# A change to a kernel

A Trainium2 kernel in raw Bass. Each change is traced through the code before it is run; then its result is given, and at the end why.

## The inputs

The reference program's inputs, by name, type and shape:

~~~text
x: float32 [1250, 768]
src: int32 [20000]
dst: int32 [20000]
edge_type_8: int32 [20000]
edge_weight: float32 [20000]
L0_gnn_W1: float32 [768, 2048]
L0_gnn_att_src1: float32 [4, 512]
L0_gnn_att_dst1: float32 [4, 512]
L0_gnn_b1: float32 [2048]
L0_gnn_W2: float32 [2048, 768]
L0_gnn_att_src2: float32 [1, 768]
L0_gnn_att_dst2: float32 [1, 768]
L0_gnn_b2: float32 [768]
L1_gnn_W1: float32 [8, 768, 768]
L1_gnn_root1: float32 [768, 768]
L1_gnn_b1: float32 [768]
L1_gnn_W2: float32 [8, 768, 768]
L1_gnn_root2: float32 [768, 768]
L1_gnn_b2: float32 [768]
L2_gnn_Wd: float32 [768, 24]
L2_gnn_bd: float32 [24]
L2_gnn_Wu: float32 [24, 768]
L2_gnn_bu: float32 [768]
L2_gnn_W1: float32 [768, 256]
L2_gnn_b1: float32 [256]
L2_gnn_W2: float32 [256, 768]
L2_gnn_b2: float32 [768]
L3_gnn_W: float32 [64, 64]
L3_gnn_attn_l: float32 [1, 12, 64]
L3_gnn_attn_r: float32 [1, 12, 64]
L3_gnn_W_res: float32 [64, 64]
~~~

## The kernel

This version passes the check below. Parts that the changes do not touch are left out, as marked.

~~~python
from contextlib import ExitStack
import concourse.bass as bass
from concourse import mybir
F32 = mybir.dt.float32
F32R = mybir.dt.float32r
BF16 = mybir.dt.bfloat16
F16 = mybir.dt.float16
I32 = mybir.dt.int32
ALU = mybir.AluOpType
ACT = mybir.ActivationFunctionType
AX_X = mybir.AxisListType.X
P = 125
NEVER = 30000.0
class Chain:
    def __init__(self, eng, done):
        self.eng, self.done, self.base, self.k = eng, done, 0, 0
    def mark(self, ins):
        ins.then_inc(self.done, 1)
        self.k += 1
    def wait(self):
        self.eng.wait_ge(self.done, self.base + self.k)
    def __call__(self, ins):
        self.mark(ins)
        self.wait()
    def loop(self, i, per):
        self.before = self.base + self.k
        self.base, self.k = self.before + i * per, 0
    def end(self, trips, per):
        assert self.k == per, f"{self.k} signals an iteration, not {per}"
        self.base, self.k = self.before + trips * per, 0
def build(nc, a, out):
    N, D = a["x"].shape
    E, = a["src"].shape
    NT = N // P
    KD = D // 128
    HD = D // 2
# ... lines 37 to 40 left out
    R = a["L1_gnn_W1"].shape[0]
# ... lines 42 to 44 left out
    assert TAIL and GT * NG <= EP
    CW = [417, 417, 416]
    CO = [0, 417, 834]
    H0, C0 = a["L0_gnn_att_src1"].shape
    KC0 = C0 // 128
    _, H3, C3 = a["L3_gnn_attn_l"].shape
# ... lines 51 to 57 left out
    ABSENT = -1e30
# ... lines 59 to 62 left out
    with ExitStack() as ctx:
        def sb(name, shape, dt=F32):
            return ctx.enter_context(nc.sbuf_tensor(name, shape, dt))
        def sem(name):
            return ctx.enter_context(nc.semaphore(name))
        def dram(name, shape, dt=F32):
            return nc.dram_tensor(name, shape, dt).ap()
        bank = [ctx.enter_context(nc.psum_tensor(f"bank{i}", [128, 512], F32)) for i in range(8)]
        ident = sb("ident", [128, 128])
# ... lines 72 to 84 left out
        degree = sb("degree", [P, NT, 16])
# ... lines 86 to 90 left out
        node = N // P * D
        fixed = 2 * node + KD * N
        REST = 26300
        XW = -(-KD * N // 16) * 16
        def placed(name, at, *shape, dt=F32R):
# ... lines 96 to 98 left out
            assert at % 16 == 0
            with nc.sbuf_tensor(name + "_before", [128, at], F32), nc.sbuf_tensor(name, [128, n], dt) as t:
# ... lines 101 to 103 left out
        xT_hi = placed("xT_hi", 2 * node, KD, N)
        xT_lo = placed("xT_lo", 2 * node + XW, KD, N)
        w_at = 2 * (node + XW)
        HW = KD * HD
# ... lines 108 to 110 left out
        arena = sb("arena", [128, fixed + REST])
        def cut(at, *shape, dt=F32, parts=128):
            n = 1
            for k in shape:
                n *= k
            if dt in (BF16, F16):
                n //= 2
            v = arena[0:parts, at:at + n]
            if dt != F32:
                v = v.bitcast(dt)
            names = "abcd"[:len(shape)]
            if len(shape) > 1:
                v = v.rearrange(f"p ({' '.join(names)}) -> p {' '.join(names)}", **dict(zip(names, shape)))
            return v
        node_a = cut(0, NT, D, parts=P)
        node_b = cut(node, NT, D, parts=P)
        xT = cut(2 * node, KD, N)
        rest = fixed
        lncount = cut(rest, NT, N, parts=P)
        at = rest + NT * N
        raw = cut(at, 4, 2, 128, dt=I32)
        rows = cut(at + 1024, 4, 2, 128)
        dst_low = cut(at + 2048, 2, 128)
        diags = cut(at + 2304, 4, 128)
        iota_half = cut(at + 2816, N, dt=F16)
        at += 2816 + N
        span = cut(at, 4)
        touch = cut(at + 4, 4, ET, parts=NT)
        reach = cut(at + 4 + 4 * ET, 8, parts=NT)
        tri = cut(at + 12 + 4 * ET, NT + 1, parts=NT)
        ew_parts = cut(at + 24 + 4 * ET, 3, EP + EP % 2, dt=BF16)
        at += 24 + 4 * ET + 2 * EP
        hot_dst = cut(at, GT, P + 1, dt=BF16)[:, :, 0:P]
        hot_src = cut(at + GT * (P + 1) // 2 + 1, GT, N, dt=BF16)
        feat = cut(at + GT * (P + 1) // 2 + 1 + GT * N // 2, GT, 16, dt=BF16)
        at = rest + NT * N
        score = cut(at, 2, N, parts=P)
        turned_score = cut(at + 2 * N, 2, NT, P, parts=P)
        w_in = cut(at + 4 * N, KD, C0)
        w_out = cut(at + 4 * N + KD * C0, KC0, D)
# ... lines 151 to 156 stand in the diff
        hidden = cut(node + NT * C0, 2, C0, parts=P)
        att_rows = cut(node + NT * C0 + 2 * C0, 2, C0, parts=P)
        b1_row = cut(node + NT * C0 + 4 * C0, C0, parts=P)
        wide_rows = cut(rest + NT * N + 4 * N, 2, D, parts=P)
        b2_row = cut(rest + NT * N + 4 * N + 2 * D, D, parts=P)
        x_slot = cut(rest + NT * N + 4 * N + 3 * D, 2, D, parts=P)
        res3 = cut(rest + NT * N, NT, D, parts=P)
        score3 = cut(2 * node, 4, N, parts=P)
        turned3 = cut(2 * node + 4 * N, 2, NT, P, parts=P)
        assert 6 * N <= KD * N
        al3 = cut(rest + NT * N + node, 2, NT, H3, parts=P)
        att3 = cut(rest + NT * N + node + 2 * NT * H3, 2, D, parts=P)
# ... lines 169 to 175 stand in the diff
        s_row_low = iota_row[0:P, :]
        mx = sb("mx", [P, 4])
        neg_mx = sb("neg_mx", [P, 4])
        den = sb("den", [P, 4])
        rden = sb("rden", [P, 4])
        al_s = sb("al_s", [P, NT])
        al_d = sb("al_d", [P, NT])
        gathered = cut(w_at, GT, D)
        pick = cut(w_at + GT * D, GT, P + 3)[:, :, 0:P]
        y_stage = cut(w_at + 6 * HW, 4, HD, parts=P)
        bias_row = cut(w_at + 6 * HW + 4 * HD, D, parts=P)
        assert w_at + 6 * HW + 4 * HD + D <= rest + REST
        wd = cut(rest, KD, BOT)
        wu = cut(rest + 256, D, parts=BOT)
        bd_col = cut(rest + 256 + D, 1, parts=BOT)
        bu_row = cut(rest + 260 + D, D, parts=P)
        tT = cut(rest + 260 + 2 * D, N, parts=BOT)
        gw1 = cut(rest + 260 + 2 * D + N, KD, G2)
        gb1_row = cut(rest + 260 + 2 * D + N + KD * G2, G2, parts=P)
        gcn_at = rest + 260 + 2 * D + N + KD * G2 + G2
        assert gcn_at <= w_at and GT * (D + 128) <= 6 * HW
        gw2 = cut(rest, KG2, D)
        zT = cut(rest + KG2 * D, KG2, N)
        gb2_row = cut(rest + KG2 * D + KG2 * N, D, parts=P)
        at = w_at + 6 * HW
# ... lines 201 to 207 stand in the diff
        consts = sem("consts")
        phase_end, gate = sem("phase_end"), sem("gate")
        loaded = sem("loaded")
        dve_step = sem("dve_step")
        rows_ready, diag_ready, spans_spread = sem("rows_ready"), sem("diag_ready"), sem("spans_spread")
        reach_ready, table_made, table_ready = sem("reach_ready"), sem("table_made"), sem("table_ready")
        edges_turned, edges_taken = sem("edges_turned"), sem("edges_taken")
# ... lines 215 to 221 stand in the diff
        score_turned, turned_taken = sem("score_turned"), sem("turned_taken")
        agg_made, agg_taken = sem("agg_made"), sem("agg_taken")
        elu_in, elu_exp, hidden_ready = sem("elu_in"), sem("elu_exp"), sem("hidden_ready")
        hidden_turned, hT_ready, part_made, part_taken = sem("hidden_turned"), sem("hT_ready"), sem("part_made"), sem("part_taken")
        h_made, h_ready = sem("h_made"), sem("h_ready")
        diag_made, s_spread, s_row_ready = sem("diag_made"), sem("s_spread"), sem("s_row_ready")
# ... lines 228 to 233 stand in the diff
        att_loaded, b1_loaded = sem("att_loaded"), sem("b1_loaded")
        x_loaded = [sem(f"x_loaded{i}") for i in range(2)]
        x_used = sem("x_used")
        bulk_loaded = sem("bulk_loaded")
        raw_loaded = [sem(f"raw_loaded{i}") for i in range(2)]
# ... lines 239 to 244 left out
        sum_made, sum_taken = sem("sum_made"), sem("sum_taken")
# ... lines 246 to 255 left out
        def next_phase(eng):
            n = phases[eng] = phases.get(eng, 0) + 1
            eng.drain().then_inc(phase_end, 1)
            eng.wait_ge(phase_end, 5 * n)
# ... lines 260 to 264 left out
        def tick(name, by=1):
            counts[name] = counts.get(name, 0) + by
            return counts[name]
        PIECES = [(k, c) for k in range(KD) for c in range(3)]
        def pe_turn(pe, name, src, kd):
            for k in range(kd):
                for c, (t0, nt) in enumerate(PARTS):
                    q = tick(name) - 1
                    if q >= 6:
                        pe.wait_ge(piece_taken, q - 5)
                    for t in range(nt):
                        ins = pe.transpose(bank[q % 6][:, t * P:(t + 1) * P], src[:, t0 + t, k * 128:(k + 1) * 128], ident[0:P, 0:P])
                    ins.then_inc(piece_made, 1)
        def act_turn(act, name, dst, kd, done=None):
            for k in range(kd):
                for c, (t0, nt) in enumerate(PARTS):
                    q = tick(name) - 1
                    act.wait_ge(piece_made, q + 1)
                    act.copy(dst[:, k, t0 * P:(t0 + nt) * P], bank[q % 6][:, 0:nt * P]).then_inc(done or piece_taken, 1)
# ... lines 284 to 290 left out
        def dve_norm(dve, chain, t, to):
            for d in range(NT):
                for h in range(2):
                    chain.mark(dve.bn_stats(stats[:, d, h], t[:, d, h * HD:(h + 1) * HD]))
            chain.wait()
            for d in range(NT):
                chain.mark(dve.bn_aggr(moments[:, d], stats[:, d].rearrange("p a b -> p (a b)")))
            chain.wait()
            dve.tensor_scalar(rstd[:], moments[:, :, 1], EPS, None, op0=ALU.add).then_inc(sqrt_in, 1)
            dve.wait_ge(sqrt_done, tick("sqrt_dve"))
            chain(dve.reciprocal(rstd[:], rstd[:]))
            for d in range(NT):
                dve.tensor_scalar(to[:, d], t[:, d], moments[:, d, 0:1], rstd[:, d:d + 1], op0=ALU.subtract, op1=ALU.mult).then_inc(ln_done, 1)
        def act_sqrt(act, name, v):
            act.wait_ge(sqrt_in, tick(name))
            act.activation(v, v, ACT.Sqrt).then_inc(sqrt_done, 1)
        def act_units(act, uh, sc, tsc, elu):
            for s in range(0, NT + 3):
# ... lines 309 to 312 left out
                if elu and 0 <= s - 3:
# ... lines 314 to 319 left out
                    act.copy(hT[:, d % 2].rearrange("p k n -> p (k n)"), bank[5][:, 0:KC0 * P]).then_inc(hT_ready, 1)
        def pe_units(pe, uh, sc, tsc, banks, feats, elu):
            for s in range(0, NT + 2):
# ... lines 323 to 326 left out
                if elu and 0 <= s - 2:
# ... lines 328 to 330 left out
                    for k in range(KC0):
                        ins = pe.transpose(bank[5][:, k * P:(k + 1) * P], hidden[:, d % 2, k * 128:(k + 1) * 128], ident[0:P, 0:P])
# ... lines 333 to 335 left out
                    for g in range(2):
                        for k in range(KC0):
                            ins = pe.matmul(bank[6 + g][0:P, 0:HD], hT[:, d % 2, k], w_out[:, k, g * HD:(g + 1) * HD],
                                            start=(k == 0), stop=(k == KC0 - 1))
                    ins.then_inc(part_made, 1)
        def dve_units(dve, chain, uh, sc, srow, leave, late, part):
            dve.wait_ge(s_row_ready, uh + 1)
            for s in range(-1, NT + 3):
                if s + 1 < NT:
                    d = s + 1
                    dve_unit_mask(dve, chain, uh * NT + d, 2, d, sc[:, d % 2], lncount[:, d], srow, s_row_low, al_d[:, d:d + 1])
                if 0 <= s - 2 < NT:
                    leave(uh * NT + (s - 2), s - 2)
                if late and 0 <= s - 2 < NT:
# ... lines 350 to 367 stand in the diff
        def dve_unit_mask(dve, chain, u, lag, d, sc, mask, srow, low, ald, between=None):
            dve.wait_ge(score_turned, piece(u - lag, 2))
            chain.mark(dve.scalar_tensor_tensor(sc, srow, ald, low, op0=ALU.add, op1=ALU.max))
            then = between() if between else None
            chain.wait()
# ... lines 373 to 375 left out
            chain(dve.tensor_tensor_reduce(out=sc, in0=sc, in1=mask, scale=1.0, scalar=FLOOR,
                                           op0=ALU.add, op1=ALU.max, accum_out=mx[:, d % 4:d % 4 + 1]))
            dve.tensor_scalar(neg_mx[:, d % 4:d % 4 + 1], mx[:, d % 4:d % 4 + 1], -1.0, None, op0=ALU.mult).then_inc(score_masked, 1)
        def pe_unit_turn(pe, u, sc):
            pe.wait_ge(weight_made, unit(u))
            for c, (t0, nt) in enumerate(PARTS):
                pe.wait_ge(turned_taken, piece(u - 1, c))
                for t in range(nt):
                    ins = pe.transpose(bank[c][0:P, t * P:(t + 1) * P], sc[:, (t0 + t) * P:(t0 + t + 1) * P], ident[0:P, 0:P])
                ins.then_inc(score_turned, 1)
        def act_unit_take(act, u, tsc):
            act.wait_ge(agg_made, unit(u - 2))
            for c, (t0, nt) in enumerate(PARTS):
                act.wait_ge(score_turned, piece(u, c))
                act.copy(tsc[:, t0:t0 + nt], bank[c][0:P, 0:nt * P].rearrange("p (t n) -> p t n", n=P)).then_inc(turned_taken, 1)
# ... lines 391 to 399 left out
        def dve_unit_rden(dve, chain, u, d):
            dve.wait_ge(agg_made, unit(u))
            q = slice(d % 4, d % 4 + 1)
            chain(dve.tensor_scalar(rden[:, q], den[:, q], TINY, None, op0=ALU.add))
            chain(dve.reciprocal(rden[:, q], rden[:, q]))
            return rden[:, q]
        def dve_diag(dve, v, ring, sd, als):
            dve.wait_ge(s_spread, unit(v - ring))
            dve.tensor_scalar(sd, ident[0:P, 0:P], als, None, op0=ALU.mult).then_inc(diag_made, 1)
# ... lines 409 to 411 left out
        def act_spread(act, v, c, b0, srow, low):
# ... lines 413 to 415 left out
            act.copy(srow[:, w], bank[b0 + c][0:P, 0:nt * P])
# ... lines 417 to 444 left out
        def sum_dve(dve, p, idx, weight, take):
            past = done_before(dve, p)
            dve.wait_ge(iota_ready, 1)
            for d in range(NT):
                first, end = run_of(dve, d)
                shift = dve.value_load(table[0:1, NT + 1 + d:NT + 2 + d], min_val=-NT * NG * GT, max_val=ET)
                with dve.Fori(first, end) as j:
                    tile = nc.s_assert_within(j * GT + shift, 0, ET - 1)
                    for k in range(GT):
                        t = tile + k
                        dve.wait_ge(slot_used[k], j + past + 1)
# ... lines 456 to 464 stand in the diff
            pe.wait_ge(iota_ready, 1)
            for d in range(NT):
                first, end = run_of(pe, d)
                acc = bank[2 * (d % 2):2 * (d % 2) + 2]
                q = tick("sum_pe")
                if q > 2:
                    pe.wait_ge(sum_taken, q - 2)
# ... lines 472 to 482 left out
                ins.then_inc(sum_made, 1)
        block = ctx.enter_context(nc.Block())
        @block.sync
        def _(sp):
            for s in y_stored:
                sp.sem_inc(s, 16)
            sp.dma_start(node_a, a["x"].rearrange("(n p) d -> p n d", p=P)).then_inc(bulk_loaded, 16)
            sp.wait_ge(rows_ready, 1)
            for i, v in enumerate([a["dst"], a["src"], a["edge_type_8"], a["edge_weight"]]):
                to = raw[:, i] if i < 3 else rows[:, i]
# ... lines 493 to 503 stand in the diff
                sp.dma_start(w_in, a["L0_gnn_W1"].rearrange("(k p) c -> p k c", p=128)[:, :, bass.ds(h * C0, C0)]).then_inc(w_in_loaded, 16)
                sp.wait_ge(agg_taken, unit(h * NT - 1))
                sp.dma_start(att_rows[:, 0], spread(a["L0_gnn_att_src1"][bass.ds(h, 1), :].rearrange("o c -> (o c)"), P)).then_inc(att_loaded, 16)
                sp.dma_start(att_rows[:, 1], spread(a["L0_gnn_att_dst1"][bass.ds(h, 1), :].rearrange("o c -> (o c)"), P)).then_inc(att_loaded, 16)
                sp.dma_start(b1_row, spread(a["L0_gnn_b1"][bass.ds(h * C0, C0)], P)).then_inc(b1_loaded, 16)
                sp.wait_ge(part_made, unit(h * NT - 1))
                sp.dma_start(w_out, a["L0_gnn_W2"][bass.ds(h * C0, C0), :].rearrange("(k p) c -> p k c", p=128)).then_inc(w_out_loaded, 16)
            next_phase(sp)
# ... lines 512 to 518 left out
            next_phase(sp)
            for c in range(2):
# ... lines 521 to 526 left out
                next_phase(sp)
            for v, t in ((wd, a["L2_gnn_Wd"].rearrange("(k p) c -> p k c", p=128)), (wu, a["L2_gnn_Wu"]),
                         (bd_col, a["L2_gnn_bd"].rearrange("(p o) -> p o", o=1)), (bu_row, spread(a["L2_gnn_bu"], P)),
                         (gw1, a["L2_gnn_W1"].rearrange("(k p) c -> p k c", p=128)), (gb1_row, spread(a["L2_gnn_b1"], P))):
                sp.dma_start(v, t).then_inc(bulk_loaded, 16)
            for c in range(2):
                sp.wait_ge(xs_ready, c + 1)
                sp.dma_start(xs_d.rearrange("(n p) c -> p n c", p=P), xs).then_inc(xs_stored, 16)
            next_phase(sp)
# ... lines 536 to 548 stand in the diff
                sp.dma_start(out[d * P:(d + 1) * P, :], node_b[:, d]).then_inc(stored[d % 2], 16)
            for i in range(2):
                sp.wait_ge(stored[i], 16 * NT // 2)
        @block.gpsimd
        def _(pool):
            pool.memset(ident[:], 0.0).then_inc(consts, 1)
            pool.memset(ones[:], 1.0).then_inc(consts, 1)
            pool.memset(zeros[:], 0.0).then_inc(consts, 1)
            pool.memset(tri, 0.0).then_inc(consts, 1)
            pool.wait_ge(consts, 4)
            pool.affine_select(out=ident[:], in_=ident[:], compare_op=ALU.not_equal, fill=1.0, base=0,
                               pattern=[[-1, 128]], channel_multiplier=1).then_inc(consts, 1)
            pool.affine_select(out=tri, in_=tri, compare_op=ALU.is_ge, fill=1.0, base=0,
# ... lines 562 to 568 stand in the diff
                pool.tensor_copy(idx_slot[:], idx_cnt[:, bass.ds(g * GT, GT)]).then_inc(pool_step, 1)
                pool.wait_ge(pool_step, g * 2 + 1)
                settle(pool)
                for k in range(GT):
                    pool.indirect_dma_start(w_slot[:, k:k + 1], None, inv_d,
# ... lines 574 to 577 left out
            next_phase(pool)
            next_phase(pool)
            pool.iota(iota_row[:], pattern=[[1, N]], base=0, channel_multiplier=0, allow_small_or_imprecise_dtypes=True).then_inc(iota_ready, 1)
            for c in range(2):
# ... lines 582 to 593 left out
                sum_pool(pool, c, y_d, D)
                next_phase(pool)
# ... lines 596 to 598 left out
            next_phase(pool)
            next_phase(pool)
            pool.memset(w3, 0.0).then_inc(w3_cleared, 1)
            next_phase(pool)
        @block.scalar
        def _(act):
            for s in (prod_taken, weight_made, hT_ready):
# ... lines 606 to 620 stand in the diff
            act_s_row(act, H0, s_row)
            act_units(act, H0, score, turned_score, False)
            act_sqrt(act, "sqrt_act", rstd[:])
            next_phase(act)
            for c in range(2):
                act_turn(act, "turn_act", xT_hi, KD, piece_high)
                for h in range(2):
                    for n in range(NT):
                        act.wait_ge(prod_made, unit((c * (R + 1) * 2 + h) * NT + n))
                        act.copy(node_a[:, n, h * HD:(h + 1) * HD], bank[(h * NT + n) % 4][0:P, 0:HD]).then_inc(prod_taken, 1)
                with act.Fori(0, R) as r:
                    for h in range(2):
                        for n in range(NT):
# ... lines 634 to 636 left out
                            act.copy(y_stage[:, i], bank[i][0:P, 0:HD]).then_inc(prod_taken, 1)
                if c == 1:
                    act_sqrt(act, "sqrt_act", rstd[:])
                next_phase(act)
            act_turn(act, "turn_act", xT, KD)
            act.wait_ge(bulk_loaded, 16 * 7)
            for c, (t0, nt) in enumerate(PARTS):
                act.wait_ge(t_made, c + 1)
                act.activation(tT[:, t0 * P:(t0 + nt) * P], bank[6][0:BOT, 0:nt * P], ACT.Relu, bias=bd_col).then_inc(t_taken, 1)
            act_turn(act, "turn_act", xT, KD)
            next_phase(act)
# ... lines 648 to 654 stand in the diff
            for n in range(NT):
                for g in range(3):
                    q = 3 * n + g
                    act.wait_ge(f_made, q + 1)
                    act.copy(res3[:, n, g * 256:(g + 1) * 256].rearrange("p (c f) -> p c f", c=2),
                             bank[q % 6][0:P, :].rearrange("p (c i f) -> p c i f", c=2, i=2)[:, :, 1]).then_inc(r_taken, 1)
            next_phase(act)
# ... lines 662 to 683 left out
            with act.Fori(0, H3 // 2 - 1) as i:
                act_pair(i, False)
            act_pair(H3 // 2 - 1, True)
            act_sqrt(act, "sqrt_act", rstd[:])
        @block.tensor
        def _(pe):
# ... lines 690 to 703 left out
            pe.matmul(bank[7][0:1, 449 + NT:449 + 2 * NT], reach[:, 2:3], ident[0:NT, 0:NT], start=True, stop=True).then_inc(table_made, 1)
            for i in range(4):
                pe.matmul(bank[i][:, 0:128], rows[:, i, 0, :], ident[:], start=True, stop=True)
                ins = pe.matmul(bank[i][:, 128:ET], rows[0:ROWS1, i, 1, :], ident[0:ROWS1, 0:ROWS1], start=True, stop=True)
            ins.then_inc(edges_turned, 1)
            pe.wait_ge(edges_taken, 1)
            pe.wait_ge(bulk_loaded, 16)
            pe_turn(pe, "turn_pe", node_a, KD)
            pe.wait_ge(piece_taken, counts["turn_pe"])
            pe.wait_ge(table_ready, 1)
            for d in range(NT):
                first, end = run_of(pe, d)
# ... lines 716 to 722 stand in the diff
                    for k in range(GT):
                        pe.wait_ge(hot_ready[k], j + 1)
                        for c in range(3):
                            pe.matmul(acc[c][0:P, 0:CW[c]], hot_dst[:, k], hot_src[:, k, CO[c]:CO[c] + CW[c]], start=False, stop=False)
                        ins = pe.matmul(acc[3][0:P, 0:16], hot_dst[:, k], feat[:, k], start=False, stop=False)
# ... lines 728 to 730 left out
                ins.then_inc(tile_counted, 1)
            next_phase(pe)
            with pe.Fori(0, H0) as h:
# ... lines 734 to 745 left out
                pe_units(pe, h, score, turned_score, lambda d: [3 + d % 2], lambda t: [h_head[:, t]], True)
            next_phase(pe)
            pe_s_row(pe, H0, s_diag)
            pe_units(pe, H0, score, turned_score, lambda d: [3 + 2 * (d % 2), 4 + 2 * (d % 2)],
                     lambda t: [node_a[:, t, 0:HD], node_a[:, t, HD:D]], False)
            next_phase(pe)
            for c in range(2):
# ... lines 753 to 771 left out
                sum_pe(pe, c, D)
                next_phase(pe)
            pe_turn(pe, "turn_pe", node_b, KD)
            pe.wait_ge(piece_taken, counts["turn_pe"])
            pe.wait_ge(bulk_loaded, 16 * 7)
# ... lines 777 to 800 left out
            next_phase(pe)
            pe_turn(pe, "turn_pe", agg2, KG2)
            pe.wait_ge(piece_taken, counts["turn_pe"])
            pe.wait_ge(bulk_loaded, 16 * 9)
            for n in range(NT):
                if n >= 2:
                    pe.wait_ge(mm_taken, 2 * NT + n - 1)
                for h in range(2):
                    for k in range(KG2):
                        ins = pe.matmul(bank[2 * (n % 2) + h][0:P, 0:HD], zT[:, k, n * P:(n + 1) * P], gw2[:, k, h * HD:(h + 1) * HD],
                                        start=(k == 0), stop=(k == KG2 - 1))
# ... lines 812 to 818 stand in the diff
            pe.wait_ge(w3T_ready, 1)
            pe.wait_ge(piece_taken, counts["turn_pe"])
            for n in range(NT):
                for g in range(3):
                    q = 3 * n + g
# ... lines 824 to 830 left out
            next_phase(pe)
# ... lines 832 to 846 left out
            with pe.Fori(0, H3 // 2 - 1) as i:
                pe_pair(i, False)
            pe_pair(H3 // 2 - 1, True)
        @block.vector
        def _(dve):
            chain = Chain(dve, dve_step)
            for s in (w_ready, score_masked, agg_taken, hidden_ready, part_taken):
                dve.sem_inc(s, PRE)
            chain.mark(dve.memset(raw[:, 0], int(NEVER)))
            chain.mark(dve.memset(raw[:, 1:3], 0))
            chain.mark(dve.memset(rows[:, 3], 0.0))
            chain.mark(dve.memset(edge[:, DST, ET:EP], NEVER))
            chain.mark(dve.memset(edge[:, SRC:EW + 1, ET:EP], 0.0))
            chain.mark(dve.memset(edge[:, REL_W], 0.0))
            chain.wait()
            dve.memset(feat, 0.0).then_inc(rows_ready, 1)
            dve.wait_ge(consts, 8)
            chain.mark(dve.tensor_copy(iota_half, iota_row[:]))
# ... lines 865 to 867 left out
            chain.mark(dve.tensor_reduce(span[:, 0:2], rows[:, 0], axis=AX_X, op=ALU.min))
            chain(dve.scalar_tensor_tensor(dst_low, rows[:, 0], NEVER, rows[:, 0], op0=ALU.is_lt, op1=ALU.mult))
            chain(dve.tensor_reduce(span[:, 2:4], dst_low, axis=AX_X, op=ALU.max))
            for i in range(4):
                ins = dve.tensor_scalar(diags[:, i], ident[:], span[:, i:i + 1], None, op0=ALU.mult)
            ins.then_inc(diag_ready, 1)
            dve.wait_ge(spans_spread, 1)
            chain.mark(dve.tensor_scalar(touch[:, 0], bank[7][0:NT, 0:ET], tile_start[0:NT], float(P), op0=ALU.subtract, op1=ALU.is_lt))
            chain(dve.tensor_scalar(touch[:, 1], bank[7][0:NT, 256:256 + ET], tile_start[0:NT], None, op0=ALU.is_ge))
            chain(dve.tensor_tensor(touch[:, 2], touch[:, 0], touch[:, 1], op=ALU.mult))
            chain.mark(dve.scalar_tensor_tensor(touch[:, 0], iota_row[0:NT, 0:ET], 1.0, touch[:, 2], op0=ALU.add, op1=ALU.mult))
            chain(dve.tensor_scalar(touch[:, 3], iota_row[0:NT, 0:ET], -1.0, float(ET), op0=ALU.mult, op1=ALU.add))
            chain.mark(dve.tensor_tensor(touch[:, 1], touch[:, 3], touch[:, 2], op=ALU.mult))
            chain(dve.tensor_reduce(reach[:, 0:1], touch[:, 0], axis=AX_X, op=ALU.max))
            chain(dve.tensor_reduce(reach[:, 1:2], touch[:, 1], axis=AX_X, op=ALU.max))
            chain(dve.tensor_scalar(reach[:, 5:6], reach[:, 1:2], 1.0, -1.0, op0=ALU.max, op1=ALU.mult))
            chain(dve.tensor_scalar(reach[:, 2:3], reach[:, 5:6], float(ET), None, op0=ALU.add))
            chain(dve.tensor_tensor(reach[:, 3:4], reach[:, 0:1], reach[:, 2:3], op=ALU.subtract))
            chain(dve.tensor_scalar(reach[:, 6:7], reach[:, 3:4], 1.0, None, op0=ALU.max))
            chain(dve.tensor_scalar(touch[:, 3, 0:NG], iota_row[0:NT, 0:NG], float(GT), reach[:, 6:7], op0=ALU.mult, op1=ALU.is_lt))
            dve.tensor_reduce(reach[:, 4:5], touch[:, 3, 0:NG], axis=AX_X, op=ALU.add).then_inc(reach_ready, 1)
            dve.wait_ge(table_made, 1)
            chain(dve.tensor_copy(diags[0:1, 0, 0:2 * NT + 1], bank[7][0:1, 448:448 + 2 * NT + 1]))
            chain.mark(dve.tensor_copy(table[:, 0:NT + 1], diags[0:1, 0, 0:NT + 1]))
            chain(dve.scalar_tensor_tensor(diags[0:1, 1, 0:NT], diags[0:1, 0, 0:NT], -float(GT), diags[0:1, 0, NT + 1:2 * NT + 1], op0=ALU.mult, op1=ALU.add))
            dve.tensor_copy(table[:, NT + 1:], diags[0:1, 1, 0:NT]).then_inc(table_ready, 1)
            dve.wait_ge(edges_turned, 1)
            for i in range(4):
                chain.mark(dve.tensor_copy(edge[:, i, 0:ET], bank[i][:, 0:ET]))
            chain.wait()
            chain(dve.scalar_tensor_tensor(edge[:, TMP], edge[:, TYP], float(N), edge[:, SRC], op0=ALU.mult, op1=ALU.add))
            chain.mark(dve.tensor_copy(idx_y[:], edge[:, TMP]))
            chain(dve.tensor_copy(idx_src[:], edge[:, SRC]))
            chain(dve.tensor_scalar(edge[:, TMP], edge[:, DST], float(N - 1), float(R), op0=ALU.min, op1=ALU.mult))
            chain(dve.tensor_tensor(edge[:, TMP], edge[:, TMP], edge[:, TYP], op=ALU.add))
            chain.mark(dve.tensor_copy(idx_cnt[:], edge[:, TMP]))
# ... lines 904 to 908 left out
            dve.drain().then_inc(edges_taken, 1)
            dve.wait_ge(table_ready, 1)
            for d in range(NT):
                first, end = run_of(dve, d)
                shift = dve.value_load(table[0:1, NT + 1 + d:NT + 2 + d], min_val=-NT * NG * GT, max_val=ET)
                with dve.Fori(first, end) as j:
                    tile = nc.s_assert_within(j * GT + shift, 0, ET - 1)
                    for k in range(GT):
                        t = tile + k
                        dve.wait_ge(hot_used[k], j + 1)
                        dve.tensor_scalar(hot_dst[:, k], iota_row[:, d * P:(d + 1) * P], edge[:, DST, bass.ds(t, 1)], None, op0=ALU.is_equal)
                        dve.tensor_scalar(hot_src[:, k], iota_half, edge[:, SRC, bass.ds(t, 1)], None, op0=ALU.is_equal)
# ... lines 921 to 946 stand in the diff
                dve.wait_ge(att_loaded, (h + 1) * 32)
                dve.wait_ge(b1_loaded, (h + 1) * 16)
                for n in range(NT):
                    dve.wait_ge(h_ready, h * NT + (n + 1))
                    for i, al in enumerate((al_s, al_d)):
                        chain(dve.tensor_tensor_reduce(out=hidden[:, i], in0=h_head[:, n], in1=att_rows[:, i], scale=1.0, scalar=0.0,
                                                       op0=ALU.mult, op1=ALU.add, accum_out=al[:, n:n + 1]))
                chain(dve.tensor_scalar(al_d[:], al_d[:], 1.0 - SLOPE, None, op0=ALU.mult))
                dve_s_row(dve, h, s_diag)
                def leave_a(u, d):
# ... lines 957 to 959 left out
                    chain(dve.scalar_tensor_tensor(hidden[:, d % 2], b, r, b1_row, op0=ALU.mult, op1=ALU.add))
                    dve.tensor_scalar(b, hidden[:, d % 2], 0.0, None, op0=ALU.min).then_inc(elu_in, 1)
                def elu_a(u, d):
                    dve.wait_ge(elu_exp, u + 1)
                    chain(dve.scalar_tensor_tensor(hidden[:, d % 2], bank[3 + d % 2][0:P, 0:C0], -1.0, hidden[:, d % 2], op0=ALU.add, op1=ALU.max))
                    settle(dve)
                    dve.drain().then_inc(hidden_ready, 1)
                    dve.drain().then_inc(agg_taken, 1)
                def part_a(u, d):
                    dve.wait_ge(part_made, unit(u))
                    for g in range(2):
# ... lines 971 to 976 stand in the diff
            dve.wait_ge(att_loaded, (H0 + 1) * 32)
            dve.wait_ge(b1_loaded, (H0 + 1) * 16)
            for n in range(NT):
                for i, al in enumerate((al_s, al_d)):
                    chain(dve.tensor_tensor_reduce(out=node_b[:, i], in0=node_a[:, n], in1=wide_rows[:, i], scale=1.0, scalar=0.0,
                                                   op0=ALU.mult, op1=ALU.add, accum_out=al[:, n:n + 1]))
            chain(dve.tensor_scalar(al_d[:], al_d[:], 1.0 - SLOPE, None, op0=ALU.mult))
            dve_s_row(dve, H0, s_diag)
            def leave_b(u, d):
                r = dve_unit_rden(dve, chain, u, d)
                for g in range(2):
                    v = slice(g * HD, (g + 1) * HD)
                    chain.mark(dve.scalar_tensor_tensor(node_b[:, d, v], bank[3 + 2 * (d % 2) + g][0:P, 0:HD], r, b2_row[:, v], op0=ALU.mult, op1=ALU.add))
                chain.wait()
                settle(dve)
                dve.drain().then_inc(agg_taken, 1)
                dve.wait_ge(x_loaded[d % 2], 16 * (d // 2 + 1))
                dve.tensor_tensor(node_b[:, d], node_b[:, d], x_slot[:, d % 2], op=ALU.add).then_inc(x_used, 1)
            dve_units(dve, chain, H0, score, s_row, leave_b, None, None)
            dve.wait_ge(x_used, NT)
            dve_norm(dve, chain, node_b, node_b)
            next_phase(dve)
            for c in range(2):
# ... lines 1000 to 1020 left out
                def take(d):
                    chain(dve.tensor_tensor(node_a[:, d], node_a[:, d], bias_row, op=ALU.add))
                    for g in range(2):
                        v = node_a[:, d, g * HD:(g + 1) * HD]
                        chain.mark(dve.tensor_tensor(v, v, bank[2 * (d % 2) + g][0:P, 0:HD], op=ALU.add))
                    chain.wait()
                    if c == 0:
                        return dve.tensor_scalar(node_a[:, d], node_a[:, d], 0.0, None, op0=ALU.max)
                    return dve.tensor_tensor(node_b[:, d], node_b[:, d], node_a[:, d], op=ALU.add)
                sum_dve(dve, c, idx_y, REL_W, take)
                if c == 1:
                    dve.wait_ge(sum_taken, 2 * NT)
                    dve_norm(dve, chain, node_b, node_b)
                next_phase(dve)
            dve.wait_ge(bulk_loaded, 16 * 7)
            for n in range(NT):
                dve.wait_ge(mm_made, n + 1)
                for g in range(2):
                    v = slice(g * HD, (g + 1) * HD)
                    chain.mark(dve.tensor_tensor(node_a[:, n, v], bank[2 * (n % 2) + g][0:P, 0:HD], bu_row[:, v], op=ALU.add))
                chain.wait()
                dve.tensor_tensor(node_a[:, n], node_a[:, n], node_b[:, n], op=ALU.add).then_inc(mm_taken, 1)
            for n in range(NT):
                dve.wait_ge(mm_made, NT + n + 1)
                dve.tensor_scalar(xs[:, n], bank[6 + n % 2][0:P, 0:G2], dinv[:, n:n + 1], None, op0=ALU.mult).then_inc(mm_taken, 1)
            dve.drain().then_inc(xs_ready, 1)
            def take_1(d):
                chain(dve.tensor_tensor(agg2[:, d], bank[2 * (d % 2)][0:P, 0:G2], xs[:, d], op=ALU.add))
                chain(dve.scalar_tensor_tensor(agg2[:, d], agg2[:, d], dinv[:, d:d + 1], gb1_row, op0=ALU.mult, op1=ALU.add))
                return dve.tensor_scalar(xs[:, d], agg2[:, d], 0.0, dinv[:, d:d + 1], op0=ALU.max, op1=ALU.mult)
            def take_2(d):
                chain(dve.tensor_tensor(agg2[:, d], bank[2 * (d % 2)][0:P, 0:G2], xs[:, d], op=ALU.add))
                return dve.tensor_scalar(agg2[:, d], agg2[:, d], dinv[:, d:d + 1], None, op0=ALU.mult)
            sum_dve(dve, 2, idx_src, EW, take_1)
            dve.drain().then_inc(xs_ready, 1)
            sum_dve(dve, 3, idx_src, EW, take_2)
            next_phase(dve)
            dve.wait_ge(bulk_loaded, 16 * 9)
            for n in range(NT):
                dve.wait_ge(mm_made, 2 * NT + n + 1)
                for g in range(2):
                    v = slice(g * HD, (g + 1) * HD)
                    chain.mark(dve.tensor_tensor(node_a[:, n, v], bank[2 * (n % 2) + g][0:P, 0:HD], gb2_row[:, v], op=ALU.add))
                chain.wait()
                dve.tensor_tensor(node_b[:, n], node_b[:, n], node_a[:, n], op=ALU.add).then_inc(mm_taken, 1)
# ... lines 1066 to 1073 stand in the diff
                    dve.wait_ge(f_made, q + 1)
                    dve.wait_ge(r_taken, q + 1)
                    dve.tensor_copy(node_a[:, n, g * 256:(g + 1) * 256].rearrange("p (c f) -> p c f", c=2),
                                    bank[q % 6][0:P, :].rearrange("p (c i f) -> p c i f", c=2, i=2)[:, :, 0]).then_inc(f_taken, 1)
                dve.wait_ge(f_taken, 3 * (n + 1))
                for i in range(2):
# ... lines 1080 to 1085 stand in the diff
            def mask_3(v, m, h, between=None):
                d = m % NT
                if d == 0:
                    dve.wait_ge(s_row_ready, h + (H0 + 2))
                q = (m // NT) % 2
                dve_unit_mask(dve, chain, v, 4, m, score3[:, m % 4], lncount[:, d], s_row3[:, q], s_low3[:, q],
                              al3[:, 1, d, bass.ds(h, 1)], between)
            def rden_3(v, k):
                dve.wait_ge(weight_made, unit(v))
                r = rden[:, k % 4:k % 4 + 1]
                chain.mark(dve.tensor_scalar(r, den[:, k % 4:k % 4 + 1], TINY, None, op0=ALU.max))
                return lambda: chain.mark(dve.reciprocal(r, r))
# ... lines 1098 to 1102 left out
            def dve_pair(i, last):
                for k in range(PAIR):
# ... lines 1105 to 1114 left out
                    else:
                        then = between()
                        if then:
                            chain.wait()
                            then()
                            chain.wait()
                    dve.wait_ge(agg_made, unit(u + k))
                    v = res3[:, d, bass.ds((i * 2 + q) * C3, C3)]
                    dve.scalar_tensor_tensor(v, bank[3 + k % 2][0:P, 0:C3], rden[:, k % 4:k % 4 + 1], v, op0=ALU.mult, op1=ALU.add).then_inc(agg_taken, 1)
            with dve.Fori(0, H3 // 2 - 1) as i:
                chain.loop(i, 4 * PAIR)
                dve_pair(i, False)
                chain.end(H3 // 2 - 1, 4 * PAIR)
            dve_pair(H3 // 2 - 1, True)
            dve.wait_ge(agg_taken, unit((H0 + 1 + H3) * NT - 1))
            for d in range(NT):
                chain.mark(dve.scalar_tensor_tensor(node_b[:, d], res3[:, d], 0.0, node_b[:, d], op0=ALU.max, op1=ALU.add))
            chain.wait()
# ... lines 1133 to 1152 left out
~~~

## The check

Each version is built for the chip and then run in the instruction-level simulator with its race detector on. The run must end, and the outputs must be finite and agree with the reference within bounds. A version can fail by a data race, a semaphore race, a deadlock, NaN or inf, wrong values, a read of memory that it has not written, or a refusal by the build. The simulator fills memory that was never written with NaN and refuses most reads of bytes that still belong to an earlier tile.

## Change 1, to the kernel above

~~~diff
--- before.py
+++ after.py
@@ -151,6 +151,10 @@
         hT = cut(at + 4 * N + 2 * KD * C0, 2, KC0, P)
         at += 4 * N + 2 * KD * C0 + 2 * KC0 * P
         s_row = cut(at, N, parts=P)
+        ln_row = cut(at - N, N, parts=P)
+        ln_own = cut(at, P, parts=P)
+        absent = cut(at + P, P, parts=P)
+        assert 2 * KC0 * P + 2 * P >= N
         s_diag = cut(at + N, 2, P + 3, parts=P)[:, :, 0:P]
         assert at + N + 256 <= rest + REST, at + N + 256 - rest
         h_head = cut(node, NT, C0, parts=P)
@@ -169,7 +173,6 @@
         w3 = cut(rest + NT * N + node + 2 * NT * H3 + 2 * D, 2, 128)
         w3T = cut(rest + NT * N + node + 2 * NT * H3 + 2 * D + 256, 2, 128)
         scratch3 = cut(rest + NT * N + node + 2 * NT * H3 + 2 * D + 512, D, parts=P)
-        ln_tmp3 = cut(rest + NT * N + node + 2 * NT * H3 + 3 * D + 512, 2, N, parts=P)
         s_row3 = cut(rest + NT * N + node + 2 * NT * H3, 2, N, parts=P)
         s_low3 = cut(rest + NT * N + node + 2 * NT * H3 + 2 * N, 2, N, parts=P)
         s_diag3 = cut(rest + NT * N + node + 2 * NT * H3 + 4 * N, 4, P + 3, parts=P)[:, :, 0:P]
@@ -201,7 +204,7 @@
         xs = cut(at, NT, G2, parts=P)
         assert at + NT * G2 <= rest + REST, at + NT * G2 - rest
         agg2 = cut(2 * node, NT, G2, parts=P)
-        count_d = dram("count_d", [N, N])
+        mask_d = dram("mask_d", [N, N])
         inv_d = dram("inv_d", [N * R, 1])
         y_d = dram("y_d", [R * N, D])
         xs_d = dram("xs_d", [N, G2])
@@ -215,7 +218,7 @@
         hot_ready = [sem(f"hot_ready{i}") for i in range(GT)]
         hot_used = [sem(f"hot_used{i}") for i in range(GT)]
         tile_counted, tile_taken = sem("tile_counted"), sem("tile_taken")
-        count_stored, inv_ready, inv_stored = sem("count_stored"), sem("inv_ready"), sem("inv_stored")
+        inv_ready, inv_stored = sem("inv_ready"), sem("inv_stored")
         pool_step, w_landed = sem("pool_step"), sem("w_landed")
         piece_made, piece_taken = sem("piece_made"), sem("piece_taken")
         score_masked, weight_made = sem("score_masked"), sem("weight_made")
@@ -228,6 +231,7 @@
         w3_cleared, w3_turned, w3T_ready = sem("w3_cleared"), sem("w3_turned"), sem("w3T_ready")
         iota_ready, bias_loaded = sem("iota_ready"), sem("bias_loaded")
         acc_cleared, ln_in, ln_out = sem("acc_cleared"), sem("ln_in"), sem("ln_out")
+        mask_step, mask_stored, mask_loaded = sem("mask_step"), sem("mask_stored"), sem("mask_loaded")
         f_made, f_taken, r_taken = sem("f_made"), sem("f_taken"), sem("r_taken")
         t_made, t_taken = sem("t_made"), sem("t_taken")
         w_in_loaded, w_out_loaded = sem("w_in_loaded"), sem("w_out_loaded")
@@ -350,18 +354,6 @@
                     late(uh * NT + (s - 2), s - 2)
                 if part and 0 <= s - 3:
                     part(uh * NT + (s - 3), s - 3)
-        def act_ln(act, which, tmp):
-            for d in range(NT):
-                act.wait_ge(ln_in, which * NT + d + 1)
-                act.activation(tmp[:, d % 2], tmp[:, d % 2], ACT.Ln).then_inc(ln_out, 1)
-        def dve_ln(dve, chain, which, tmp):
-            for d in range(NT + 1):
-                if d < NT:
-                    chain(dve.tensor_scalar(tmp[:, d % 2], lncount[:, d], 1.0, None, op0=ALU.max))
-                    dve.tensor_scalar(lncount[:, d], lncount[:, d], 0.5, ABSENT, op0=ALU.is_lt, op1=ALU.mult).then_inc(ln_in, 1)
-                if d:
-                    dve.wait_ge(ln_out, which * NT + d)
-                    chain(dve.tensor_tensor(lncount[:, d - 1], lncount[:, d - 1], tmp[:, (d - 1) % 2], op=ALU.add))
         def act_unit_exp(act, u, d, sc):
             act.wait_ge(score_masked, unit(u))
             act.activation(sc, sc, ACT.Exp, bias=neg_mx[:, d % 4:d % 4 + 1], accum_out=den[:, d % 4:d % 4 + 1]).then_inc(weight_made, 1)
@@ -456,9 +448,11 @@
                         dve.tensor_copy(idx_slot[:, k:k + 1], idx[:, bass.ds(t, 1)])
                         dve.tensor_scalar(pick[:, k], iota_row[:, d * P:(d + 1) * P], edge[:, DST, bass.ds(t, 1)],
                                           edge[:, weight, bass.ds(t, 1)], op0=ALU.is_equal, op1=ALU.mult).then_inc(pick_ready[k], 1)
-                q = tick("sum_dve")
-                dve.wait_ge(sum_made, q)
-                take(d).then_inc(sum_taken, 1)
+                if d:
+                    dve.wait_ge(sum_made, p * NT + d)
+                    take(d - 1).then_inc(sum_taken, 1)
+            dve.wait_ge(sum_made, (p + 1) * NT)
+            take(NT - 1).then_inc(sum_taken, 1)
         def sum_pe(pe, p, width):
             halves = [(h * HD, HD) for h in range(2)] if width == D else [(0, width)]
             past = done_before(pe, p)
@@ -493,11 +487,8 @@
                 sp.dma_start(to[0:128, 0, :], v[0:128 * 128].rearrange("(t e) -> t e", e=128)).then_inc(loaded, 16)
                 sp.dma_start(to[0:FULL - 128, 1, :], v[128 * 128:FULL * 128].rearrange("(t e) -> t e", e=128)).then_inc(loaded, 16)
                 sp.dma_start(to[FULL - 128:FULL - 127, 1, 0:TAIL], v[FULL * 128:E].rearrange("(t e) -> t e", e=TAIL)).then_inc(loaded, 16)
-            sp.wait_ge(tile_taken, NT)
-            sp.dma_start(count_d.rearrange("(n p) s -> p n s", p=P), lncount).then_inc(count_stored, 16)
             sp.wait_ge(inv_ready, 1)
             sp.dma_start(inv_d.rearrange("(n p r) o -> p n (r o)", p=P, r=R), inv_count[:]).then_inc(inv_stored, 16)
-            sp.wait_ge(count_stored, 16)
             next_phase(sp)
             with sp.Fori(0, H0) as h:
                 sp.wait_ge(h_made, unit(h * NT - 1))
@@ -536,13 +527,13 @@
             sp.dma_start(gw2, a["L2_gnn_W2"].rearrange("(k p) c -> p k c", p=128)).then_inc(bulk_loaded, 16)
             sp.dma_start(gb2_row, spread(a["L2_gnn_b2"], P)).then_inc(bulk_loaded, 16)
             next_phase(sp)
-            sp.dma_start(lncount, count_d.rearrange("(n p) s -> p n s", p=P)).then_inc(bulk_loaded, 16)
             sp.dma_start(att3[:, 0], spread(a["L3_gnn_attn_l"][0].rearrange("h c -> (h c)"), P)).then_inc(bulk_loaded, 16)
             sp.dma_start(att3[:, 1], spread(a["L3_gnn_attn_r"][0].rearrange("h c -> (h c)"), P)).then_inc(bulk_loaded, 16)
             sp.wait_ge(w3_cleared, 1)
             for i, w in enumerate((a["L3_gnn_W"], a["L3_gnn_W_res"])):
                 for q in range(2):
                     sp.dma_start(w3[q * C3:(q + 1) * C3, i, q * C3:(q + 1) * C3], w).then_inc(bulk_loaded, 16)
+            sp.dma_start(lncount, mask_d.rearrange("(n p) s -> p n s", p=P)).then_inc(mask_loaded, 16)
             next_phase(sp)
             for d in range(NT):
                 sp.wait_ge(ln_done, 3 * NT + d + 1)
@@ -562,7 +553,22 @@
                                pattern=[[-1, NT + 1]], channel_multiplier=1).then_inc(consts, 1)
             pool.iota(iota_row[:], pattern=[[1, N]], base=0, channel_multiplier=0, allow_small_or_imprecise_dtypes=True).then_inc(consts, 1)
             pool.iota(start_i, pattern=[[1, 1]], base=0, channel_multiplier=P).then_inc(consts, 1)
-            next_phase(pool)
+            chain = Chain(pool, mask_step)
+            for d in range(NT):
+                own = lncount[:, d, d * P:(d + 1) * P]
+                pool.wait_ge(tile_taken, 4 * (d + 1))
+                chain.mark(pool.tensor_scalar(ln_row, lncount[:, d], 1.0, None, op0=ALU.max))
+                chain(pool.tensor_tensor(ln_own, own, ident[0:P, 0:P], op=ALU.add))
+                chain.mark(pool.tensor_scalar(absent, ln_own, 0.5, ABSENT, op0=ALU.is_lt, op1=ALU.mult))
+                chain(pool.tensor_scalar(lncount[:, d], lncount[:, d], 0.5, ABSENT, op0=ALU.is_lt, op1=ALU.mult))
+                pool.tensor_scalar(ln_own, ln_own, 1.0, None, op0=ALU.max).then_inc(ln_in, 1)
+                if d == NT - 2:
+                    next_phase(pool)
+                pool.wait_ge(ln_out, 2 * (d + 1))
+                chain(pool.tensor_tensor(lncount[:, d], lncount[:, d], ln_row, op=ALU.add))
+                pool.dma_start(mask_d[d * P:(d + 1) * P, :], lncount[:, d]).then_inc(mask_stored, 16)
+                pool.wait_ge(mask_stored, 16 * (d + 1))
+                chain(pool.tensor_tensor(own, absent, ln_own, op=ALU.add))
             pool.memset(node_a, 0.0).then_inc(acc_cleared, 1)
             pool.wait_ge(inv_stored, 16)
             with pool.Fori(0, NG) as g:
@@ -606,15 +612,27 @@
                 act.sem_inc(s, PRE)
             act.sem_inc(turned_taken, 3 * PRE)
             act_turn(act, "turn_act", xT, KD)
-            act_ln(act, 0, score)
+            def act_logs(d):
+                act.wait_ge(ln_in, d + 1)
+                act.activation(ln_row, ln_row, ACT.Ln).then_inc(ln_out, 1)
+                act.activation(ln_own, ln_own, ACT.Ln).then_inc(ln_out, 1)
+            for d in range(NT):
+                act.wait_ge(tile_counted, d + 1)
+                for c in range(3):
+                    act.copy(lncount[:, d, CO[c]:CO[c] + CW[c]], bank[4 * (d % 2) + c][0:P, 0:CW[c]]).then_inc(tile_taken, 1)
+                act.copy(degree[:, d], bank[4 * (d % 2) + 3][0:P, 0:16]).then_inc(tile_taken, 1)
+                if d:
+                    act_logs(d - 1)
             act_sqrt(act, "sqrt_act", dinv[:])
             next_phase(act)
+            act_logs(NT - 1)
             with act.Fori(0, H0) as h:
                 for n in range(NT):
                     act.wait_ge(h_made, unit(h * NT + n))
                     if n == 0:
                         act.wait_ge(agg_made, unit(h * NT - 1))
                     act.copy(h_head[:, n], bank[5 + n % 2][0:P, 0:C0]).then_inc(h_ready, 1)
+                act.wait_ge(acc_cleared, 1)
                 act_s_row(act, h, s_row)
                 act_units(act, h, score, turned_score, True)
             next_phase(act)
@@ -648,7 +666,6 @@
             act_turn(act, "turn_act", zT, KG2)
             act_sqrt(act, "sqrt_act", rstd[:])
             next_phase(act)
-            act_ln(act, 1, ln_tmp3)
             act_turn(act, "turn_act", xT, KD)
             act.wait_ge(w3_turned, 1)
             act.copy(w3T.rearrange("p a b -> p (a b)"), bank[6][:, 0:256]).then_inc(w3T_ready, 1)
@@ -716,7 +733,7 @@
                 acc = bank[4 * (d % 2):4 * (d % 2) + 4]
                 widths = CW + [16]
                 if d >= 2:
-                    pe.wait_ge(tile_taken, d - 1)
+                    pe.wait_ge(tile_taken, 4 * (d - 1))
                 for b, w in zip(acc, widths):
                     pe.matmul(b[0:P, 0:w], zeros[0:1, 0:P], iota_row[0:1, 0:w], start=True, stop=False)
                 with pe.Fori(first, end) as j:
@@ -812,7 +829,7 @@
                 ins.then_inc(mm_made, 1)
             next_phase(pe)
             pe_turn(pe, "turn_pe", node_b, KD)
-            pe.wait_ge(bulk_loaded, 16 * 16)
+            pe.wait_ge(bulk_loaded, 16 * 15)
             for i in range(2):
                 ins = pe.transpose(bank[6][:, i * 128:(i + 1) * 128], w3[:, i], ident[:])
             ins.then_inc(w3_turned, 1)
@@ -921,26 +938,15 @@
                         dve.tensor_scalar(feat[:, k, 0:R], iota_row[:, 0:R], edge[:, TYP, bass.ds(t, 1)], None, op0=ALU.is_equal)
                         ins = dve.tensor_copy(feat[:, k, R:R + 3], ew_parts[:, :, bass.ds(t, 1)].rearrange("p c o -> p (c o)"))
                         ins.then_inc(hot_ready[k], 1)
-                dve.wait_ge(tile_counted, d + 1)
-                for c in range(3):
-                    dve.tensor_copy(lncount[:, d, CO[c]:CO[c] + CW[c]], bank[4 * (d % 2) + c][0:P, 0:CW[c]])
-                chain.mark(dve.tensor_copy(degree[:, d], bank[4 * (d % 2) + 3][0:P, 0:16]))
-                chain.wait()
-                dve.drain().then_inc(tile_taken, 1)
+            dve.wait_ge(tile_taken, 4 * NT)
             chain(dve.tensor_scalar(inv_count[:], degree[:, :, 0:R], 1.0, None, op0=ALU.max))
             dve.reciprocal(inv_count[:], inv_count[:]).then_inc(inv_ready, 1)
             chain(dve.tensor_tensor(dinv[:], degree[:, :, R], degree[:, :, R + 1], op=ALU.add))
             chain(dve.scalar_tensor_tensor(dinv[:], dinv[:], 1.0, degree[:, :, R + 2], op0=ALU.add, op1=ALU.add))
-            dve.wait_ge(count_stored, 16)
-            for d in range(NT):
-                chain.mark(dve.tensor_tensor(lncount[:, d, d * P:(d + 1) * P], lncount[:, d, d * P:(d + 1) * P], ident[0:P, 0:P], op=ALU.add))
-            chain.wait()
-            dve_ln(dve, chain, 0, score)
             dve.drain().then_inc(sqrt_in, 1)
             dve.wait_ge(sqrt_done, tick("sqrt_dve"))
             chain(dve.reciprocal(dinv[:], dinv[:]))
             next_phase(dve)
-            dve.wait_ge(acc_cleared, 1)
             A_STEPS = 8 * NT + 1
             with dve.Fori(0, H0) as h:
                 chain.loop(h, A_STEPS)
@@ -971,6 +977,7 @@
                         v = node_a[:, d, g * HD:(g + 1) * HD]
                         ins = dve.tensor_tensor(v, v, bank[6 + g][0:P, 0:HD], op=ALU.add)
                     ins.then_inc(part_taken, 1)
+                dve.wait_ge(acc_cleared, 1)
                 dve_units(dve, chain, h, score, s_row, leave_a, elu_a, part_a)
                 chain.end(H0, A_STEPS)
             next_phase(dve)
@@ -1066,8 +1073,7 @@
             dve.wait_ge(mm_taken, 3 * NT)
             dve_norm(dve, chain, node_b, node_b)
             next_phase(dve)
-            dve.wait_ge(bulk_loaded, 16 * 16)
-            dve_ln(dve, chain, 1, ln_tmp3)
+            dve.wait_ge(bulk_loaded, 16 * 15)
             for n in range(NT):
                 for g in range(3):
                     q = 3 * n + g
@@ -1080,6 +1086,7 @@
                     chain(dve.tensor_tensor(scratch3, node_a[:, n], att3[:, i], op=ALU.mult))
                     chain(dve.tensor_reduce(al3[:, i, n], scratch3.rearrange("p (h c) -> p h c", c=C3), axis=AX_X, op=ALU.add))
             next_phase(dve)
+            dve.wait_ge(mask_loaded, 16)
             chain(dve.tensor_scalar(al3[:, 1], al3[:, 1], 1.0 - SLOPE, None, op0=ALU.mult))
             def diag_3(v, k, h, t):
                 dve_diag(dve, v, 4, s_diag3[:, k % 4], al3[:, 0, t, bass.ds(h, 1)])
~~~

### Trace

1. Hunks in order.
 - Layout: `ln_row` at `at - N`, `ln_own` at `at`, `absent` at `at + P`, and an assert. `ln_tmp3` is dropped.
 - DRAM and semaphores: `count_d` becomes `mask_d`, `count_stored` goes, and `mask_step, mask_stored, mask_loaded` are added.
 - `act_ln`/`dve_ln` are removed.
 - `sum_dve`: `take` runs one group late.
 - sync: the count store goes, and `lncount` is loaded from `mask_d` on `mask_loaded`.
 - gpsimd: a mask loop over `d` with `next_phase` inside at `d == NT - 2`.
 - scalar: copies of `lncount` and `degree` from PSUM, `act_logs`, and a wait on `acc_cleared`.
 - tensor: `tile_taken` waits in fours, `bulk_loaded` 16 to 15.
 - vector: evacuation removed, waits moved.

2. Sizes. `CW` gives N = 417+417+416 = 1250, P = 125, NT = 10. `res3[:, n, g * 256:(g + 1) * 256]` with three groups gives D = 768, so KD = 6 and HD = 384. `bank[5][:, 0:KC0 * P]` must fit 512 columns, so KC0 ≤ 4. The new `assert 2 * KC0 * P + 2 * P >= N` needs 250·KC0 + 250 ≥ 1250, so KC0 ≥ 4. Hence KC0 = 4 and C0 = 512. In `node_b`, `h_head`, `hidden`, `att_rows` and `b1_row` take 15·512 = 7680 = NT·D, which agrees. The assert holds with equality.

3. Space. `at + N + 256` relative to `rest` is 12500 + 12144 + 1250 + 256 = 26150, under REST 26300. `ln_own` and `absent` fill 250 words of `s_row`. No growth, so this closes.

4. What lies under `ln_row`? Relative to `rest + NT*N`:
 - `w_in`: 5000 to 8072
 - `w_out`: 8072 to 11144 (KC0·D = 3072)
 - `hT`: 11144 to 12144 (2·4·125 = 1000)
 - `at` afterwards: 12144

 `ln_row = cut(at - N, ...)` is 10894 to 12144. `hT` holds only 1000 of its 1250 words, so 250 words, 10894 to 11144, are the tail of `w_out` (k = 3, columns 518 to 767). The assert leaves exactly this 2·P excess. Is `w_out` written while `ln_row` is live? Step 6 takes this up.

5. Mask loop, d = 0. `pool.wait_ge(tile_taken, 4)` follows four scalar copies of row 0. The pool writes `ln_row`, `ln_own`, `absent` and `lncount[:, 0]`, chained on `mask_step`. `ln_in` becomes 1. On scalar, `act_logs(0)` runs in iteration d = 1 and raises `ln_out` to 2. The pool adds, stores, waits `mask_stored` 16, then writes the diagonal block. For d = 1 the next write of `ln_row` follows the chained read. Operands are all SBUF, legal for this engine. A middle trip, d = 5, has waits 24, `ln_out` 12, `mask_stored` 96, all reached.
 Could the phase inside the loop deadlock? At d = 8 the pool raises `ln_in` to 9 and then enters `next_phase`. Scalar's last in-phase `act_logs` call is `act_logs(8)`, which waits for 9. Scalar then runs `act_sqrt`, which waits only for vector, and reaches its own `next_phase`; `act_logs(9)` comes after it and waits for `ln_in` 10, which the pool raises after the barrier. No cycle.

6. What runs past the barrier? After `if d == NT - 2: next_phase(pool)`, the pool still executes `chain(pool.tensor_tensor(lncount[:, d], lncount[:, d], ln_row, op=ALU.add))` for d = 8. For d = 9 it then writes `ln_row` anew with `pool.tensor_scalar(ln_row, ...)`, scalar applies `act.activation(ln_row, ln_row, ACT.Ln)`, and the pool reads it again. So `ln_row` is live well into the head phase.
 In that phase sync runs, at h = 0:
 - `sp.wait_ge(h_made, unit(h * NT - 1))`
 - the `w_in` load
 - `sp.wait_ge(agg_taken, unit(h * NT - 1))`
 - three small loads
 - `sp.wait_ge(part_made, unit(h * NT - 1))`
 - `sp.dma_start(w_out, ...)`

 None of these waits names `acc_cleared`, `ln_out` or `mask_step`.

7. Do the `unit(-1)` waits delay it anyway? The definition of `unit` is left out. The printed code raises `agg_taken` by PRE at the start, and scalar waits `agg_made` for `unit(u - 2)` at the first unit, so units below 0 are met by initial counts. `part_made` is raised after the product that multiplies by `w_out`, so the first load of `w_out` cannot depend on a real part. At h = 0 sync therefore issues the load soon after the barrier. The load writes all 128 partitions of 8072 to 11144, including 10894 to 11144. Against it stand the pool's read for d = 8, its write for d = 9, scalar's logarithm and the last add. Nothing orders either side: none of sync's waits before this load follows the mask work that the pool and scalar do after the barrier. `w_out_loaded` is not waited on by the pool, nor by the printed scalar code before `act_logs(NT - 1)`.

8. Does another `acc_cleared` wait cover this? `act.wait_ge(acc_cleared, 1)` precedes `act_s_row` and `dve.wait_ge(acc_cleared, 1)` precedes `dve_units`. These protect `s_row` (over `ln_own`, `absent`), `hT`, `lncount` and `node_a`, but both are on compute engines; sync has none before `w_out`. Step 7 stands: unordered access to the same SBUF bytes, with a corrupted mask or weight as its numerical effect.

9. Evacuation. Scalar raises `tile_taken` by 4 per group. PE at d = 2 waits 4, at d = 9 waits 32, which matches groups 0 and 7 emptied. Vector waits 40 before reading `degree`. Closed.

10. `sum_dve`. At group d vector finishes its picks, then takes d - 1. PE's group d needs the take of d - 2, which vector issues at the end of trip d - 1. The wait `p * NT + d` equals the groups made through d - 1; the tail waits `(p + 1) * NT`, so for p = 0 the last is 10. Banks 2·(d%2) alternate. No cycle.

11. Reload. The bulk count drops by one DMA: 9 + 2 + 4 = 15, matching `16 * 15`. `mask_d` rows are each waited on by the pool before later phases, and vector waits `mask_loaded` 16 before using `lncount`. Closed.

12. Weighing. The mask arithmetic, phase barrier, counts and late take hold. The fault is the 250-word overlap of `ln_row` with `w_out`, live across the barrier while sync reloads `w_out` with no ordering. It exists on every schedule because no semaphore path joins the two sides, so the race detector should object before any value is compared. The forecast is a data race.

Verdict before the run: it fails with a data race (chance of passing: 5 in 100).

### Result

The version failed with a data race.

~~~text
RaceCondition: Single-core race (core 0)
WRITE(arena) without proper synchronization with prior op READ(arena) which is Pool instruction #83, but this WRITE is only synchronized with Pool instructions through #82. The current op is SDMA packets on HWDGE queue of SP (qSPDynamicHW) engines 0,1,2,3,4,5,6,7,8,9,10,11,12,13,14,15 (#18 on engine 0).
Prior Instruction I-702 :  PL TensorTensor wait:S[ln_out]>=18 out=[dt.float32@arena_set+32860:[[49160, 125], [1, 1250]]] in=[dt.float32@arena_set+32860:[[49160, 125], [1, 1250]], dt.float32@arena_set+46254:[[49160, 125], [1, 1250]]] op=AluOpType.add  update:S[mask_step]++1
Current Instruction I-98 :  SP DMACopy out=[dt.float32@arena_set+43432:[[49160, 128], [768, 4], [1, 768]], R64[SP_bcreg0_lo:SP_bcreg0_hi]] in=[dt.float32@in_L0_gnn_W2_dram_set:R[SP_tmp_96][[768, 128], [98304, 4], [1, 768]], R64[SP_bcreg0_lo:SP_bcreg0_hi]] queue=qSPDynamicHW mode=Copy oob_is_err=True cce_op=AluOpType.bypass single_packet=False ant_dge_precooked=True  update:S[w_out_loaded]+=16
~~~

## Trying a fix

Steps 6 and 7 found this. The prior add reads `ln_row` at 46254, with `ln_out` at 18 for d = 8; the current DMA fills `w_out` from 43432 through 46503. Sync needs `acc_cleared`, which also covers d = 9, before that load alone.

~~~diff
--- before.py
+++ after.py
@@ -499,4 +499,5 @@
                 sp.dma_start(b1_row, spread(a["L0_gnn_b1"][bass.ds(h * C0, C0)], P)).then_inc(b1_loaded, 16)
                 sp.wait_ge(part_made, unit(h * NT - 1))
+                sp.wait_ge(acc_cleared, 1)
                 sp.dma_start(w_out, a["L0_gnn_W2"][bass.ds(h * C0, C0), :].rearrange("(k p) c -> p k c", p=128)).then_inc(w_out_loaded, 16)
             next_phase(sp)
~~~

The pool raises `acc_cleared` only after its last chained add, which itself follows `ln_out` 20, so every access to `ln_row` precedes the load. The pool and scalar steps before that signal need no `w_out`, so no cycle arises, and the count stays 1 for every h. No space changes. The other loads of the phase miss the three mask buffers. What remains is a later fault that the first one hid, perhaps at a left-out line; passing is likely. Chance of passing: 87 in 100.

The patched version passed the check.

The run confirms that `acc_cleared` closes the race and that no second fault shows; the patched version was not run on a chip. It cures the fault and keeps the change. It gives up the first `w_out` load's overlap with the last mask work, and waits also for the d = 9 store and the clearing of `node_a`. The placement of `ln_row` is another place to mend. No hunk was tested alone.

## Why change 1 failed

The rule that decides the case, from the message, is that a write must be ordered after earlier reads of the same words. Before the change the first set of logarithms used `score`, and its `dve_ln` and `act_ln` finished before the barrier, so no mask scratch was live when SP loaded the head's weights.

A chip could be harmed too (not run): by the Trainium skill's DMA page a DMA is held back only by the waits of its issuing sequencer, and SP waited here for nothing that follows the mask work, so weights could land in live scratch, or the d = 9 writes could spoil the loaded weights.

The trace in hindsight. Steps 4, 6 and 7 decided it and hold: the overlap 10894 to 11144, the life of `ln_row` past the barrier, and the unguarded load. The message's pair is one of those that step 7 listed. Step 7 rested partly on `unit`, whose definition is left out; it inferred that the waits below unit 0 are met at the start, and the result bears that out. The closures in steps 5 and 9 to 11 are supported by the patched version, which adds one wait and passes, though no run tested them one by one.

To carry over. When a scratch buffer is overlaid on others and its use is carried past a phase barrier, add up the exact words it covers and check that every later writer, DMA loads included, is ordered after its last use, by a wait of its own or through other waits.
